# A change to a kernel

A Trainium2 kernel in Tile. Each change is traced through the code before it is run; then its result is given, and at the end why.

## The reference

~~~python
import numpy as np
import jax
import jax.numpy as jnp
def _softmax(x, axis=-1):
    return jax.nn.softmax(x, axis=axis)
def _gelu(x):
    return jax.nn.gelu(x, approximate=True)
def _silu(x):
    return jax.nn.silu(x)
def _sigmoid(x):
    return jax.nn.sigmoid(x)
def _layernorm(x, axis=-1, eps=1e-5):
    m = jnp.mean(x, axis=axis, keepdims=True)
    v = jnp.var(x, axis=axis, keepdims=True)
    return (x - m) / jnp.sqrt(v + eps)
def _scatter_add(tgt, idx, src, axis=0):
    return tgt.at[idx].add(src)
def _segment_sum(src, seg, n):
    return jax.ops.segment_sum(src, seg, n)
kernel_name = 'mk_adj_preln_d2_adj_512_650f68'
def setup_inputs(seed: int = 0):
    np.random.seed(seed)
    _w = jnp.asarray
    def _rec_inputs():
        import jax
        import jax.numpy as jnp
        _gk = jax.random.key(seed)
        x = -0.0005207 + 1.001 * jax.random.normal(jax.random.fold_in(_gk, 1), (2708, 512), jnp.float32)
        _w = (1.0 + jnp.arange(2708, dtype=jnp.float32)) ** -0.5
        _w = _w / _w.mean()
        _pij = jnp.clip(0.00590842 * _w[:, None] * _w[None, :], 0.0, 1.0)
        _a = jax.random.uniform(jax.random.fold_in(_gk, 2), (2708, 2708)) < _pij
        _af = _a.astype(jnp.float32)
        adj = _af
        return x, adj
    x, adj = _rec_inputs()
    def _L0_gnn_setup():
        import jax, jax.numpy as jnp
        import numpy as np
        NEG_INF = -10000000000.0
        LEAKY_ALPHA = 0.2
        key = jax.random.key(seed)
        k1, k2, k3, k4, k5 = jax.random.split(key, 5)
        N, F, H, D = (4096, 512, 8, 64)
        X = jax.random.normal(k1, (N, F), dtype=jnp.float32)
        A = jax.random.randint(k2, (N, N), 0, 2).astype(jnp.float32)
        W = jax.random.normal(k3, (H, F, D), dtype=jnp.float32) * (1.0 / np.sqrt(F))
        b = jnp.zeros((H, D), dtype=jnp.float32)
        a_self = jax.random.normal(k4, (H, D), dtype=jnp.float32) * (1.0 / np.sqrt(D))
        a_neigh = jax.random.normal(k5, (H, D), dtype=jnp.float32) * (1.0 / np.sqrt(D))
        return {'X': X, 'A': A, 'W': W, 'b': b, 'a_self': a_self, 'a_neigh': a_neigh}
    _L0_gnn_all = _L0_gnn_setup()
    _L0_gnn_in = {k: v for k, v in _L0_gnn_all.items() if k in ('W', 'b', 'a_self', 'a_neigh', )}
    del _L0_gnn_all
    def _L1_gnn_setup():
        import jax, jax.numpy as jnp
        import numpy as np
        N, D_IN, D_ATTN, STEPS, P_NUC, TAU = (4096, 512, 64, 2, 0.9, 1.0)
        LN_EPS = 1e-05
        def _xavier(key, shape):
            fan_in, fan_out = (shape[-2], shape[-1])
            lim = np.sqrt(6.0 / (fan_in + fan_out))
            return jax.random.uniform(key, shape, jnp.float32, -lim, lim)
        def _adj_from_feats(Xa, W1, W2, W3):
            Q = Xa @ W1
            K = Xa @ W3
            logits = Q @ W2 @ K.T / TAU
            idx = jnp.argsort(-logits, axis=1)
            vals = jnp.take_along_axis(logits, idx, axis=1)
            csum = jnp.cumsum(jax.nn.softmax(vals, axis=1), axis=1)
            k_i = jnp.sum(csum < P_NUC, axis=1) + 1
            ranks = jnp.arange(logits.shape[1])[None, :]
            keep_sorted = ranks < k_i[:, None]
            inv = jnp.argsort(idx, axis=1)
            keep = jnp.take_along_axis(keep_sorted, inv, axis=1)
            masked = jnp.where(keep, logits, -jnp.inf)
            return jax.nn.softmax(masked, axis=1)
        key = jax.random.key(seed)
        ks = jax.random.split(key, 9)
        return {'X': jax.random.normal(ks[0], (N, D_IN), jnp.float32), 'S': jax.random.uniform(ks[1], (N, N), jnp.float32), 'W1': _xavier(ks[2], (D_IN, D_ATTN)), 'W2': _xavier(ks[3], (D_ATTN, D_ATTN)), 'W3': _xavier(ks[4], (D_IN, D_ATTN)), 'U1': _xavier(ks[5], (STEPS, D_IN, D_IN)), 'U2': _xavier(ks[6], (STEPS, D_IN, D_IN)), 'U3': _xavier(ks[7], (STEPS, D_IN, D_IN)), 'gamma': jnp.ones((D_IN,), jnp.float32), 'beta': jnp.zeros((D_IN,), jnp.float32)}
    _L1_gnn_all = _L1_gnn_setup()
    _L1_gnn_in = {k: v for k, v in _L1_gnn_all.items() if k in ('W1', 'W2', 'W3', 'U1', 'U2', 'U3', 'gamma', 'beta', )}
    del _L1_gnn_all
    return {
        "x": x,
        "adj": adj,
        "L0_gnn_W": _L0_gnn_in["W"],
        "L0_gnn_b": _L0_gnn_in["b"],
        "L0_gnn_a_self": _L0_gnn_in["a_self"],
        "L0_gnn_a_neigh": _L0_gnn_in["a_neigh"],
        "L1_gnn_W1": _L1_gnn_in["W1"],
        "L1_gnn_W2": _L1_gnn_in["W2"],
        "L1_gnn_W3": _L1_gnn_in["W3"],
        "L1_gnn_U1": _L1_gnn_in["U1"],
        "L1_gnn_U2": _L1_gnn_in["U2"],
        "L1_gnn_U3": _L1_gnn_in["U3"],
        "L1_gnn_gamma": _L1_gnn_in["gamma"],
        "L1_gnn_beta": _L1_gnn_in["beta"],
    }
def reference(x, adj, L0_gnn_W, L0_gnn_b, L0_gnn_a_self, L0_gnn_a_neigh, L1_gnn_W1, L1_gnn_W2, L1_gnn_W3, L1_gnn_U1, L1_gnn_U2, L1_gnn_U3, L1_gnn_gamma, L1_gnn_beta):
    import jax
    import jax.numpy as jnp
    def _L0_gnn_ref(X, A, W, b, a_self, a_neigh):
        import jax, jax.numpy as jnp
        import numpy as np
        NEG_INF = -10000000000.0
        LEAKY_ALPHA = 0.2
        feats = jnp.einsum('nf,hfd->hnd', X, W)
        e_self = jnp.einsum('hnd,hd->hn', feats, a_self)
        e_neigh = jnp.einsum('hnd,hd->hn', feats, a_neigh)
        dense = e_self[:, :, None] + e_neigh[:, None, :]
        dense = jnp.where(dense >= 0, dense, LEAKY_ALPHA * dense)
        mask = NEG_INF * (1.0 - A)
        dense = dense + mask[None, :, :]
        attn = jax.nn.softmax(dense, axis=-1)
        out = jnp.einsum('hnm,hmd->hnd', attn, feats) + b[:, None, :]
        H, N, D = out.shape
        out = jnp.transpose(out, (1, 0, 2)).reshape(N, H * D)
        return jax.nn.relu(out)
    def _L1_gnn_ref(X, S, W1, W2, W3, U1, U2, U3, gamma, beta):
        import jax, jax.numpy as jnp
        import numpy as np
        N, D_IN, D_ATTN, STEPS, P_NUC, TAU = (4096, 512, 64, 2, 0.9, 1.0)
        LN_EPS = 1e-05
        def _xavier(key, shape):
            fan_in, fan_out = (shape[-2], shape[-1])
            lim = np.sqrt(6.0 / (fan_in + fan_out))
            return jax.random.uniform(key, shape, jnp.float32, -lim, lim)
        def _adj_from_feats(Xa, W1, W2, W3):
            Q = Xa @ W1
            K = Xa @ W3
            logits = Q @ W2 @ K.T / TAU
            idx = jnp.argsort(-logits, axis=1)
            vals = jnp.take_along_axis(logits, idx, axis=1)
            csum = jnp.cumsum(jax.nn.softmax(vals, axis=1), axis=1)
            k_i = jnp.sum(csum < P_NUC, axis=1) + 1
            ranks = jnp.arange(logits.shape[1])[None, :]
            keep_sorted = ranks < k_i[:, None]
            inv = jnp.argsort(idx, axis=1)
            keep = jnp.take_along_axis(keep_sorted, inv, axis=1)
            masked = jnp.where(keep, logits, -jnp.inf)
            return jax.nn.softmax(masked, axis=1)
        n = X.shape[0]
        S = S + jnp.eye(n, dtype=X.dtype)
        Rf = S / jnp.clip(S.sum(axis=1, keepdims=True), 1e-12)
        Rb = S / jnp.clip(S.sum(axis=0), 1e-12)[:, None]
        Xf, Xb, Xa = (X, X, X)
        Z = jnp.zeros_like(X)
        for s in range(STEPS):
            A = _adj_from_feats(Xa, W1, W2, W3)
            Xf = Rf @ Xf
            Xb = Rb @ Xb
            Xa = A @ Xa
            Z = Z + (Xf @ U1[s] + Xb @ U2[s] + Xa @ U3[s])
        Y = X + Z
        mu = Y.mean(axis=-1, keepdims=True)
        var = Y.var(axis=-1, keepdims=True)
        return (Y - mu) / jnp.sqrt(var + LN_EPS) * gamma + beta
    h = jnp.maximum(_layernorm(x, axis=-1), 0.0)
    x = x + _L0_gnn_ref(h, adj, L0_gnn_W, L0_gnn_b, L0_gnn_a_self, L0_gnn_a_neigh)
    h = jnp.maximum(_layernorm(x, axis=-1), 0.0)
    x = x + _L1_gnn_ref(h, adj, L1_gnn_W1, L1_gnn_W2, L1_gnn_W3, L1_gnn_U1, L1_gnn_U2, L1_gnn_U3, L1_gnn_gamma, L1_gnn_beta)
    return x
~~~

## The kernel

This version passes the check below. Parts that the changes do not touch are left out, as marked.

~~~python
import math
from contextlib import ExitStack
import concourse.bass as bass
import concourse.tile as tile
from concourse import mybir
from concourse.masks import make_identity
from concourse._compat import with_exitstack
F32 = mybir.dt.float32
BF16 = mybir.dt.bfloat16
I32 = mybir.dt.int32
U8 = mybir.dt.uint8
F32R = mybir.dt.float32r
AF = mybir.ActivationFunctionType
OP = mybir.AluOpType
AX = mybir.AxisListType
PSUM = bass.MemoryType.PSUM
# ... lines 17 to 21 left out
P = 128
LEAKY_ALPHA = 0.2
# ... lines 24 to 29 left out
ABOUT = (0.88, 1.0, 1.12)
# ... lines 31 to 58 left out
):
    nc = tc.nc
    N, D = x.shape
    H, _, DH = w_gat.shape
    DA = w1.shape[1]
    STEPS = u1.shape[0]
    assert D == H * DH == 512 and STEPS == 2 and DA == 64
    KD = D // P
    NT = -(-N // P)
    rows = [min(P, N - i * P) for i in range(NT)]
    cols = [slice(i * P, i * P + rows[i]) for i in range(NT)]
# ... lines 70 to 73 left out
    TG = 4
    tgroups = [list(range(g, min(g + TG, NT))) for g in range(0, NT, TG)]
    G = 2
    pairs = [list(range(g, min(g + G, NT))) for g in range(0, NT, G)]
    quads = [list(range(g, min(g + 2 * G, NT))) for g in range(0, NT, 2 * G)]
    dram = ctx.enter_context(tc.tile_pool(name="dram", bufs=1, space=DRAM))
    const = ctx.enter_context(tc.tile_pool(name="const", bufs=1))
# ... lines 81 to 90 left out
    en_d = dram.tile([H, N], F32, name="en_d")
    rank_d = dram.tile([NT * P], BF16, name="rank_d")
    ident = const.tile([P, P], F32, name="ident")
# ... lines 94 to 103 left out
    def moments(pool, src, pr):
        st = pool.tile([P, 6], F32, name="ln_st")
        mv = pool.tile([P, 2], F32, name="ln_mv")
        rs = pool.tile([P, 1], F32, name="ln_rs")
        nc.vector.bn_stats(st[:pr], src)
        nc.vector.bn_aggr(mv[:pr], st[:pr])
        nc.gpsimd.tensor_scalar(rs[:pr], mv[:pr, 1:2], LN_EPS, None, op0=OP.add)
        nc.gpsimd.tensor_tensor(rs[:pr], rs[:pr], nhalf[:pr], OP.pow)
        return mv[:pr, 0:1], rs[:pr]
    def transposed(pool, psum, src, pr, name):
        pt = psum.tile([P, KD, P], F32, name="t")
        for k in range(KD):
            nc.tensor.transpose(pt[:, k, :pr], src[:pr, k * P:(k + 1) * P], ident[:pr, :pr])
        dst = pool.tile([P, KD, P], F32, name=name)
        nc.scalar.copy(dst[:, :, :pr], pt[:, :, :pr])
        return dst
    kw = const.tile([P, KD, 2 * DA], F32, name="kw")
    def project(pool, pk, v_t, t, s):
        pr = rows[t]
        for k in range(KD):
            nc.tensor.matmul(pk[:, :pr], lhsT=kw[:, k, :], rhs=v_t[:, k, :pr], start=(k == 0), stop=(k == KD - 1))
        big = pool.tile([P, P], F32, name="kq_b")
        hl = pool.tile([P, 2, P], F32, name="kq_hl")
        if pr < P:
            nc.gpsimd.memset(hl, 0.0)
        nc.scalar.copy(hl[:, 1, :pr], pk[:, :pr])
        nc.scalar.mul(big[:, :pr], pk[:, :pr], 4097.0)
        high, x = hl[:, 0, :pr], hl[:, 1, :pr]
        nc.gpsimd.tensor_tensor(high, big[:, :pr], x, op=OP.subtract)
        nc.gpsimd.tensor_tensor(high, big[:, :pr], high, op=OP.subtract)
        nc.gpsimd.tensor_tensor(x, x, high, op=OP.subtract)
        nc.gpsimd.dma_start(out=kq_d[s][:, :, t * P:(t + 1) * P], in_=hl)
    def split_rows(pool, eng, x, t, to):
        pr = rows[t]
# ... lines 138 to 141 left out
        eng.tensor_tensor(hl[:pr, 1], x, hl[:pr, 0], op=OP.subtract)
        nc.gpsimd.dma_start(out=to[t * P:(t + 1) * P], in_=hl)
    C = 1.0 - LEAKY_ALPHA
    DV = DH + 1
    HG = 4
    hgroups = [list(range(g, min(g + HG, H))) for g in range(0, H, HG)]
    NB = -(-NT // TG)
    tchunks = []
    for c in range(NB):
        t0 = tchunks[-1][-1] + 1 if c else 0
        tchunks.append(list(range(t0, t0 + NT // NB + (c < NT % NB))))
    with ExitStack() as l0:
        big = l0.enter_context(tc.tile_pool(name="l0", bufs=1))
        fw = big.tile([P, NT, H, DV], F32, name="fw")
        kk = big.tile([P, NT, H], F32, name="kk")
        b_b = big.tile([P, D], F32, name="b_b")
        fsum = big.tile([P, D], F32, name="fsum")
        lone = big.tile([P, NT], F32, name="lone")
        lone_n = big.tile([P, NT], F32, name="lone_n")
        cpart = big.tile([P, NT, len(tchunks)], F32, name="cpart")
        nc.sync.dma_start(out=b_b, in_=row_bcast(b_gat, D))
        beta_b = big.tile([P, D], F32, name="beta_b")
# ... lines 164 to 169 stand in the diff
                    out=w_sb[:, k, :].rearrange("p (h d) -> p h d", h=H),
                    in_=w_gat[:, k * P:(k + 1) * P, :].rearrange("h p d -> p h d"),
                )
            wa = wp.tile([P, KD, 2 * H], F32, name="wa")
            for i, vec in enumerate((a_self, a_neigh)):
                v_b = pp.tile([P, D], F32, name="v_b")
                nc.sync.dma_start(out=v_b, in_=row_bcast(vec, D))
                for k in range(KD):
                    prod = pp.tile([P, D], F32, name="prod")
                    nc.vector.tensor_mul(prod, w_sb[:, k, :], v_b)
                    nc.vector.tensor_reduce(wa[:, k, i * H:(i + 1) * H],
                                            prod.rearrange("p (h d) -> p h d", h=H),
                                            axis=AX.X, op=OP.add)
            nc.sync.dma_start(out=kw[:, :, :DA], in_=w3.rearrange("(k p) a -> p k a", p=P))
            w1_sb = wp.tile([P, KD, DA], F32, name="w1_sb")
            w2_sb = wp.tile([DA, DA], F32, name="w2_sb")
            w1_t = wp.tile([DA, KD, P], F32, name="w1_t")
            nc.sync.dma_start(out=w1_sb, in_=w1.rearrange("(k p) a -> p k a", p=P))
            nc.sync.dma_start(out=w2_sb, in_=w2)
            pw_t = ps.tile([P, KD, P], F32, name="tp")[:DA]
            for k in range(KD):
                nc.tensor.transpose(pw_t[:, k], w1_sb[:, k], ident)
            nc.scalar.copy(w1_t, pw_t)
            pw = ps.tile([P, D], F32, name="pf")[:, :KD * DA].rearrange("p (k a) -> p k a", k=KD)
            for k in range(KD):
# ... lines 195 to 235 stand in the diff
            for k in range(KD):
                hsum_b = pp.tile([P, P], F32, name="hsum_b")
                nc.vector.tensor_copy(hsum_b, hsum[:, k:k + 1].to_broadcast([P, P]))
                nc.tensor.matmul(psum_f, lhsT=hsum_b, rhs=w_sb[:, k, :],
                                 start=(k == 0), stop=(k == KD - 1))
            nc.scalar.copy(fsum, psum_f)
        adjp = l0.enter_context(tc.tile_pool(name="l0adj", bufs=2))
        rbp = l0.enter_context(tc.tile_pool(name="l0r", bufs=2))
        tp = l0.enter_context(tc.tile_pool(name="l0t", bufs=10))
        work = l0.enter_context(tc.tile_pool(name="l0work", bufs=2))
        small = l0.enter_context(tc.tile_pool(name="l0small", bufs=3))
        halves = l0.enter_context(tc.tile_pool(name="l0halves", bufs=1))
        ps_o = l0.enter_context(tc.tile_pool(name="l0pso", bufs=6, space=PSUM))
        ps_t = l0.enter_context(tc.tile_pool(name="l0pst", bufs=1, space=PSUM))
        def row_sums(t):
            pr = rows[t]
            arow = adjp.tile([P, N], F32, name="arow", bufs=1)
            nc.sync.dma_start(out=arow[:pr], in_=adj[cols[t], :])
            nc.scalar.activation(arow[:pr], arow[:pr], AF.Copy, accum_out=rsum[:pr, t:t + 1])
            nc.gpsimd.tensor_scalar(lone[:pr, t:t + 1], rsum[:pr, t:t + 1], 0.0, None, op0=OP.is_equal)
            nc.gpsimd.tensor_scalar(lone_n[:pr, t:t + 1], lone[:pr, t:t + 1], float(N), None, op0=OP.mult)
        def shares(grp, n0, cw):
            r_b = rbp.tile([P, HG, 512], F32, name="r_b")
            nc.sync.dma_start(
                out=r_b[:, :len(grp), :cw],
# ... lines 261 to 283 stand in the diff
                    nc.vector.tensor_scalar(den[:pr, grp[0]:grp[-1] + 1], pn[:pr, :, DH],
                                            lone_n[:pr, t:t + 1], None, op0=OP.add)
                nc.vector.reciprocal(rden[:pr], den[:pr])
                for pn, grp in zip(pns, hgroups):
                    s = slice(grp[0], grp[-1] + 1)
                    nc.vector.scalar_tensor_tensor(o3[:pr, s, :], f3[:pr, s, :], lone[:pr, t:t + 1],
                                                   pn[:pr, :, :DH], op0=OP.mult, op1=OP.add)
                nc.gpsimd.tensor_mul(o3[:pr], o3[:pr], rden[:pr].unsqueeze(2).to_broadcast([pr, H, DH]))
                nc.gpsimd.tensor_add(o[:pr], o[:pr], b_b[:pr])
            def normed():
                xt, o = held
                nc.vector.scalar_tensor_tensor(o[:pr], o[:pr], 0.0, xt[:pr], op0=OP.max, op1=OP.add)
                held.extend(moments(small, o[:pr], pr))
                nc.gpsimd.tensor_add(xt[:pr], o[:pr], beta_b[:pr])
# ... lines 298 to 317 stand in the diff
            n0, n1 = tiles[0] * P, min((tiles[-1] + 1) * P, N)
            cw = n1 - n0
            r_bs = [shares(grp, n0, cw) for grp in hgroups[:1]]
            a_c = []
            for t in range(NT):
                pr = rows[t]
                a_c.append(adjp.tile([P, 512], F32, name="a_c", bufs=NT + 2))
                nc.sync.dma_start(out=a_c[t][:pr, :cw], in_=adj_t[cols[t], n0:n1])
# ... lines 326 to 329 left out
                nc.scalar.activation(s_c[:pr, :cw], a_c[t][:pr, :cw], AF.Copy,
                                     accum_out=cpart[:pr, t, ci:ci + 1])
                if t in tiles:
                    d = slice(t * P - n0, t * P - n0 + pr)
                    nc.gpsimd.tensor_tensor(s_c[:pr, d], s_c[:pr, d].bitcast(F32), ident[:pr, :pr], op=OP.add)
                nc.sync.dma_start(out=s_d[t * P:(t + 1) * P, n0:n0 + wide], in_=s_c[:, :wide].bitcast(F32))
            for t in tiles:
                row_sums(t)
# ... lines 338 to 344 stand in the diff
                        e = tp.tile([P, 512], F32, name="e")
                        nc.vector.scalar_tensor_tensor(e[:pr, :cw], r_b[:pr, i, :cw], kk[:pr, t, hd:hd + 1],
                                                       a_c[t][:pr, :cw], op0=OP.max, op1=OP.mult)
                        nc.tensor.matmul(po[i][:, :cw], lhsT=fw[:pr, t, hd, :], rhs=e[:pr, :cw],
                                         start=(t == 0), stop=(t == NT - 1))
                    for stage in later.pop(t, ()):
# ... lines 351 to 359 stand in the diff
        if NFULL:
            nc.vector.tensor_reduce(csum[:, :NFULL], cpart[:, :NFULL, :], axis=AX.X, op=OP.add)
        if NFULL < NT:
            nc.vector.tensor_reduce(csum[:rows[-1], NFULL:], cpart[:rows[-1], NFULL:, :], axis=AX.X, op=OP.add)
    for r, c0, c1 in [(P, 0, NFULL), (rows[-1], NFULL, NT)]:
        if c0 == c1:
            continue
        s = (slice(0, r), slice(c0, c1))
# ... lines 368 to 381 left out
    NA = len(ABOUT)
    down = const.tile([P, 1], F32, name="down")
    below_d = const.tile([P, P], BF16, name="below_d")
    with tc.tile_pool(name="ramps", bufs=1) as pool:
# ... lines 386 to 389 left out
        nc.vector.scalar_tensor_tensor(ones, across, 1.0, ident, op0=OP.mult, op1=OP.mult, accum_out=down)
        nc.vector.tensor_scalar(below_d, across, down, None, op0=OP.is_lt)
    class Logits:
# ... lines 393 to 395 left out
        def queries(self):
            _, small, _ = self.pools
            self.q = []
            for t in self.grp:
# ... lines 400 to 403 left out
                self.q.append(q)
        def products(self):
            wide, small, ps_l = self.pools
            for q, t in zip(self.q, self.grp):
                pr = rows[t]
                p = wide.tile([P, N], F32, name="p", bufs=4)
                for c0, c1 in chunks:
                    pl = ps_l.tile([P, 512], F32, name="t")
                    for i in range(2):
                        nc.tensor.matmul(pl[:, :c1 - c0], lhsT=q[:, i], rhs=self.keys[:, c0:c1],
                                         start=(i == 0), stop=(i == 1))
                    nc.scalar.copy(p[:pr, c0:c1], pl[:pr, :c1 - c0])
                self.p.append(p)
        def exp(self, looks=True):
            _, small, _ = self.pools
# ... lines 419 to 421 left out
            self.half = small.tile([P, G], F32, name="half")
            self.pts = small.tile([P, NA, 3, G], F32, name="pts")
            self.th = small.tile([P, NA, G], F32, name="th_a")
            self.thr, self.top, self.cap = (small.tile([P, G], F32, name=n) for n in ("thr", "top", "cap"))
            self.nth = small.tile([P, NA, G], F32, name="nth", bufs=1)
            self.above = small.tile([P, NA, G], F32, name="above", bufs=1)
            self.signs = small.tile([P, NA, G], F32, name="signs", bufs=1)
# ... lines 429 to 477 left out
    def search(lg, looked, early, late):
        (wide, small, _), grp, ps_, tot, thr, s = lg.pools, lg.grp, lg.p, lg.tot, lg.thr, lg.s
# ... lines 480 to 484 left out
        keep = [wide.tile([P, N], F32, name="keep") for _ in tiles]
# ... lines 486 to 572 left out
        left = vec("left")
# ... lines 574 to 614 left out
        def bisect():
# ... lines 616 to 631 left out
            half = junk.shape[1]
# ... lines 633 to 648 left out
        def finish(go):
# ... lines 650 to 708 left out
            v.tensor_tensor(over, den, cut, op=OP.subtract)
# ... lines 710 to 712 left out
        def branch(go):
# ... lines 714 to 728 left out
            for arm in tc.Switch({DVE: what}, (1 << G) + 1):
                if 0 < arm < 1 << G:
                    ties([x for x in tiles if arm >> x[0] & 1])
                elif arm == 1 << G and go == 0:
# ... lines 733 to 735 left out
                elif arm == 1 << G and go == 1:
# ... lines 737 to 739 left out
                elif arm == 1 << G:
# ... lines 741 to 743 left out
        rden = small.tile([P, G], F32, name="rden1")
        v.reciprocal(rden, den)
        return keep, rden
    for s in range(STEPS):
        last = s == STEPS - 1
        with ExitStack() as st:
            big = st.enter_context(tc.tile_pool(name=f"s{s}big", bufs=1))
            wide = st.enter_context(tc.tile_pool(name=f"s{s}wide", bufs=2))
            sp = st.enter_context(tc.tile_pool(name=f"s{s}sp", bufs=4 if last else 3))
            work = st.enter_context(tc.tile_pool(name=f"s{s}work", bufs=2))
            up = st.enter_context(tc.tile_pool(name=f"s{s}u", bufs=4))
            parts = None if last else st.enter_context(tc.tile_pool(name=f"s{s}parts", bufs=2))
            small = st.enter_context(tc.tile_pool(name=f"s{s}small", bufs=2))
            ps_t = st.enter_context(tc.tile_pool(name=f"s{s}pst", bufs=2, space=PSUM))
            ps_a = st.enter_context(tc.tile_pool(name=f"s{s}psa", bufs=2, space=PSUM))
            ps_s = st.enter_context(tc.tile_pool(name=f"s{s}pss", bufs=1, space=PSUM))
            va = big.tile([P, NT, D], F32, name="va")
            keys = big.tile([P, N], F32R, name="keys")
            h = (NT - NT % G - G) * P
            for c in (slice(0, h), slice(h, N)):
                for i in range(2):
                    nc.sync.dma_start(out=keys[i * DA:(i + 1) * DA, c].bitcast(F32), in_=kq_d[s][:DA, i, c])
            rank = big.tile([P, N], BF16, name="rank") if last else None
            def values():
                for t in range(NT):
                    nc.sync.dma_start(out=va[:rows[t], t, :], in_=(xa_d if last else va_d)[cols[t], :])
            if last:
                g_b = big.tile([P, D], F32, name="g_b")
                nc.sync.dma_start(out=g_b, in_=row_bcast(gamma, D))
            def part(half, b):
                if b // 2 >= len(quads):
                    return []
# ... lines 776 to 787 stand in the diff
                    nc.sync.dma_start(out=s_r[:, :w].bitcast(F32),
                                      in_=s_d[c * P:(c + 1) * P, quad[0] * P:quad[0] * P + w])
                    for j in range(len(quad)):
                        for h in range(2):
                            nc.tensor.matmul(half[j], lhsT=s_r[:, j * P:(j + 1) * P], rhs=hl[:, h],
                                             start=(c == 0 and h == 0), stop=(c == NT - 1 and h == 1))
                def scaled(t, ps, i, inv, to):
                    pr = rows[t]
                    x = work.tile([P, D], F32, name="xe")
                    nc.scalar.activation(x[:pr], ps[:pr], AF.Copy, scale=inv[:pr, t:t + 1])
                    nc.gpsimd.dma_start(out=xfb_d[i, cols[t], :], in_=x[:pr])
                    if not last:
                        split_rows(parts, nc.vector, x[:pr], t, to)
                steps += [lambda c=c: product(c) for c in cs]
                if last or not first:
                    for j, t in enumerate(quad):
                        if first or not last:
                            steps.append(lambda j=j, t=t: scaled(t, half[j], 0, rinv, fhl_d))
                        if not first:
                            steps.append(lambda j=j, t=t: scaled(t, half[j], 1, cinv, bhl_d))
                return steps
            def paced(steps, n):
                for step in steps[:n]:
                    step()
                del steps[:n]
            def diffused(grp):
                out_ = []
                for i in range(2):
                    for t in grp:
                        x = work.tile([P, D], F32, name=f"x{i}")
                        nc.sync.dma_start(out=x[:rows[t]], in_=xfb_d[i, cols[t], :])
                        out_.append(x)
                return out_[:len(grp)], out_[len(grp):]
            def attended(grp, keep, rden, fills, others, then):
                def turned(i, t, cs):
                    pr = rows[t]
                    pt = ps_t.tile([P, TG, P], F32, name="t")
                    at = work.tile([P, TG, P], F32, name="at")
                    for j, c in enumerate(cs):
                        nc.tensor.transpose(pt[:rows[c], j, :pr], keep[i][:pr, cols[c]], ident[:pr, :pr])
                    full = sum(rows[c] == P for c in cs)
                    for r, j0, j1 in ((P, 0, full), (rows[cs[-1]], full, len(cs))):
                        if j0 < j1:
                            nc.scalar.copy(at[:r, j0:j1, :pr], pt[:r, j0:j1, :pr])
                    return at
                steps = [(i, t, cs) for i, t in enumerate(grp) for cs in tgroups]
                at = turned(*steps[0])
                xa = []
                total = len(others)
                for n, (i, t, cs) in enumerate(steps):
                    pr = rows[t]
                    nxt = turned(*steps[n + 1]) if n + 1 < len(steps) else then()
                    if n >= 3:
                        paced(fills, 1 + i if last else 1 if n > 8 else 2)
                    if cs[0] == 0:
                        pa = ps_a.tile([P, D], F32, name="a")
                    for j, c in enumerate(cs):
                        nc.tensor.matmul(pa[:pr], lhsT=at[:rows[c], j, :pr], rhs=va[:rows[c], c, :],
                                         start=(c == 0), stop=(c == NT - 1))
                    if not last:
                        paced(others, 1 + i)
                    elif i or len(grp) == 1:
                        paced(others, (total + 10) // 13)
                    if cs[-1] == NT - 1:
                        xa.append(work.tile([P, D], F32, name="xa"))
                        nc.scalar.activation(xa[i][:pr], pa[:pr], AF.Copy, scale=rden[:pr, i:i + 1])
                        if not last:
                            nc.gpsimd.dma_start(out=xa_d[cols[t], :], in_=xa[i][:pr])
                    at = nxt
                return xa, at
            def turned_rows(grp, v):
                return [transposed(up, ps_t, v[i], rows[t], "v_t") for i, t in enumerate(grp)]
            def mixed(grp, v_t, xb, xa, others, fills):
                pz = [ps_a.tile([P, D], F32, name="a") for _ in grp]
                for n, u in enumerate((u1, u2, u3)):
                    nxt = turned_rows(grp, (xb, xa)[n]) if n < 2 else None
                    for k in range(KD):
                        u_k = up.tile([P, D], F32, name="u_k", bufs=4 if last else 3)
                        nc.sync.dma_start(out=u_k, in_=u[s, k * P:(k + 1) * P, :])
                        for i, t in enumerate(grp):
                            nc.tensor.matmul(pz[i][:rows[t]], lhsT=v_t[i][:, k, :rows[t]], rhs=u_k,
                                             start=(n == 0 and k == 0), stop=(n == 2 and k == KD - 1))
                        paced(others, 1)
                        if n < 2 and k < 3:
                            paced(fills, 1)
                    if n == 2 and not last:
                        for i, t in enumerate(grp):
                            project(small, ps_t.tile([P, 512], F32, name="t"), v_t[i], t, s + 1)
                    v_t = nxt
                out_ = []
                for i, t in enumerate(grp):
                    pr = rows[t]
                    y = work.tile([P, D], F32, name="yo")
                    nc.scalar.copy(y[:pr], pz[i][:pr])
                    z = work.tile([P, D], F32, name="xw", bufs=2) if last else va[:, t, :]
                    if last:
                        nc.sync.dma_start(out=z[:pr], in_=y_d[cols[t], :])
                    nc.gpsimd.tensor_tensor(y[:pr], y[:pr], z[:pr], op=OP.add)
                    if not last:
                        nc.gpsimd.dma_start(out=y_d[cols[t], :], in_=y[:pr])
                    out_.append((t, y))
                return out_
            def normed(t, y):
                pr = rows[t]
                mean, rs = moments(small, y[:pr], pr)
                xb = work.tile([P, D], F32, name="xw", bufs=2)
                nc.sync.dma_start(out=xb[:pr], in_=xb_d[cols[t], :])
                def rest():
                    nc.vector.scalar_tensor_tensor(y[:pr], y[:pr], mean, g_b[:pr], op0=OP.subtract, op1=OP.mult)
                    nc.vector.scalar_tensor_tensor(y[:pr], y[:pr], rs, xb[:pr], op0=OP.mult, op1=OP.add)
                    nc.gpsimd.dma_start(out=out[cols[t], :], in_=y[:pr])
                return rest
            def ranks():
                same = wide.tile([P, N], F32, name="keep")
                mask = wide.tile([P, N], F32, name="keep").bitcast(BF16)[:, :(NT + 1) * P]
                junk = wide.tile([P, -(-N // 4) * 2], F32, name="junk", bufs=1).bitcast(BF16)[:, :N]
# ... lines 904 to 909 left out
                for c0, c1 in chunks:
                    pl = ps_t.tile([P, 512], F32, name="t")
                    nc.tensor.matmul(pl[:, :c1 - c0], lhsT=ramp, rhs=keys[:, c0:c1], start=True, stop=True)
                    nc.scalar.copy(same[:, c0:c1], pl[:, :c1 - c0])
                for cs in tgroups:
                    pt = ps_t.tile([P, TG, P], F32, name="t")
                    for j, c in enumerate(cs):
                        nc.tensor.transpose(pt[:rows[c], j], same[:, cols[c]], ident)
                    full = [c for c in cs if rows[c] == P]
                    for r, c0, c1 in ((P, cs[0], cs[0] + len(full)), (rows[cs[-1]], cs[0] + len(full), cs[-1] + 1)):
                        if c0 < c1:
                            nc.scalar.copy(own[:r, c0:c1], pt[:r, c0 - cs[0]:c1 - cs[0], 0])
                def counted(ts):
                    for t in ts:
                        pr = rows[t]
# ... lines 925 to 929 left out
                def spread():
                    pt = ps_t.tile([P, TG, P], F32, name="t")
                    nc.tensor.transpose(pt[:NT, 0], rk, ident)
                    rk_t = small.tile([NT, P], BF16, name="rk_t", bufs=1)
                    nc.scalar.copy(rk_t, pt[:NT, 0])
                    nc.sync.dma_start(out=rank_d.rearrange("(t p) -> t p", p=P), in_=rk_t)
                    nc.sync.dma_start(out=rank, in_=row_bcast(rank_d, N))
# ... lines 937 to 939 left out
            pools = (wide, small, ps_t)
            NP = len(pairs)
            with tc.manual_schedule(engines={PE, ACT, DVE, SP}):
                counted, spread = ranks() if last else (None, None)
                lg = [Logits(pools, s, grp, keys, rank) for grp in pairs[:1]]
                lg[0].queries()
                lg[0].products()
                steps = lg[0].exp(looks=False)
                if last:
                    counted()
                for step in steps:
                    step()
                half = []
                lg += [Logits(pools, s, grp, keys, rank) for grp in pairs[1:2]]
                lg[1].queries()
                for step in part(half, 0):
                    step()
# ... lines 957 to 972 stand in the diff
                        return lambda: [rest() for rest in norms]
# ... lines 974 to 988 stand in the diff
                        for rest in norms:
                            rest()
                        late()
                if last:
                    for rest in [normed(t, y) for t, y in done]:
                        rest()
# ... lines 995 to 998 left out
def kernel(**inputs):
# ... lines 1000 to 1006 left out
    for name in _INS:
# ... lines 1008 to 1010 left out
        args.append(nc.dram_tensor(f"in_{name}_dram", a.shape, _mybir.dt.from_np(a.dtype), kind="ExternalInput").ap())
    for i, (shape, dtype) in enumerate(_OUTS):
        dt = _mybir.dt.from_np(_np.dtype(dtype))
        args.append(nc.dram_tensor(f"out_{i}_dram", shape, dt, kind="ExternalOutput").ap())
# ... lines 1015 to 1019 left out
~~~

## The check

Each version is built for the chip and then run in the instruction-level simulator with its race detector on. The run must end, and the outputs must be finite and agree with the reference within bounds. A version can fail by a data race, a semaphore race, a deadlock, NaN or inf, wrong values, a read of memory that it has not written, or a refusal by the build. The simulator fills memory that was never written with NaN and refuses most reads of bytes that still belong to an earlier tile. Tile gives a tile its slot at its first write; tiles of one tag take their slots in the order in which the code first writes them, while other ready work may be reordered; a deadlock over slots is found when the kernel is built.

## Change 1, to the kernel above

~~~diff
--- before.py
+++ after.py
@@ -164,6 +164,16 @@
         nc.sync.dma_start(out=beta_b, in_=row_bcast(beta, D))
         with tc.tile_pool(name="l0w", bufs=1) as wp, tc.tile_pool(name="l0p", bufs=2) as pp, \
                 tc.tile_pool(name="l0ps", bufs=2, space=PSUM) as ps:
+            def cleared(t):
+                pr = rows[t]
+                xt = pp.tile([P, D], F32, name="xt", bufs=3)
+                nc.sync.dma_start(out=xt[:pr], in_=x[cols[t], :])
+                h = pp.tile([P, D], F32, name="h", bufs=3)
+                mean, rs = moments(pp, xt[:pr], pr)
+                nc.vector.tensor_scalar(h[:pr], xt[:pr], mean, rs, op0=OP.subtract, op1=OP.mult)
+                nc.gpsimd.tensor_scalar(h[:pr], h[:pr], 0.0, None, op0=OP.max)
+                return h
+            hts = [cleared(t) for t in range(min(2, NT))]
             w_sb = wp.tile([P, KD, D], F32, name="w_sb")
             for k in range(KD):
                 nc.sync.dma_start(
@@ -195,41 +205,44 @@
                 nc.tensor.matmul(pw[:, k], lhsT=w1_t[:, k], rhs=w2_sb, start=True, stop=True)
             nc.scalar.copy(kw[:, :, DA:], pw)
             hs = wp.tile([P, KD, NT], F32, name="hs")
-            r_t = wp.tile([H, N], F32, name="r_t")
             for t in range(NT):
                 pr = rows[t]
-                xt = pp.tile([P, D], F32, name="xt", bufs=3)
-                nc.sync.dma_start(out=xt[:pr], in_=x[cols[t], :])
-                h = pp.tile([P, D], F32, name="h")
-                mean, rs = moments(pp, xt[:pr], pr)
-                nc.vector.tensor_scalar(h[:pr], xt[:pr], mean, rs, op0=OP.subtract, op1=OP.mult)
-                nc.gpsimd.tensor_scalar(h[:pr], h[:pr], 0.0, None, op0=OP.max)
+                h = hts[t]
                 pt = ps.tile([P, KD, P], F32, name="tp")
                 h_t = pp.tile([P, KD, P], F32, name="h_t")
                 for k in range(KD):
                     nc.tensor.transpose(pt[:, k, :pr], h[:pr, k * P:(k + 1) * P], ident[:pr, :pr])
+                if t + 2 < NT:
+                    hts.append(cleared(t + 2))
                 for k in range(KD):
                     nc.scalar.activation(h_t[:, k, :pr], pt[:, k, :pr], AF.Copy,
                                          accum_out=hs[:, k, t:t + 1])
                 pf = ps.tile([P, D], F32, name="pf")
-                pe = ps.tile([P, H], F32, name="pe")
-                pr_t = ps.tile([H, P], F32, name="pr_t")
-                for k in range(KD):
-                    nc.tensor.matmul(pe[:pr], lhsT=h_t[:, k, :pr], rhs=wa[:, k, H:],
-                                     start=(k == 0), stop=(k == KD - 1))
-                for k in range(KD):
-                    nc.tensor.matmul(pr_t[:, :pr], lhsT=wa[:, k, :H], rhs=h_t[:, k, :pr],
-                                     start=(k == 0), stop=(k == KD - 1))
+                pe = ps.tile([P, 2 * H], F32, name="pe")
                 for k in range(KD):
                     nc.tensor.matmul(pf[:pr], lhsT=h_t[:, k, :pr], rhs=w_sb[:, k, :],
                                      start=(k == 0), stop=(k == KD - 1))
-                nc.scalar.activation(fw[:pr, t, :, DH], pe[:pr], AF.Exp)
-                nc.scalar.activation(kk[:pr, t, :], pe[:pr], AF.Exp, scale=-C)
-                nc.scalar.activation(r_t[:, cols[t]], pr_t[:, :pr], AF.Exp, scale=C)
+                for k in range(KD):
+                    nc.tensor.matmul(pe[:pr], lhsT=h_t[:, k, :pr], rhs=wa[:, k, :],
+                                     start=(k == 0), stop=(k == KD - 1))
+                nc.scalar.activation(fw[:pr, t, :, DH], pe[:pr, H:], AF.Exp)
+                nc.scalar.activation(kk[:pr, t, :], pe[:pr, H:], AF.Exp, scale=-C)
+                if t % TG == 0:
+                    es = pp.tile([P, TG, H], F32, name="es")
+                    if t + TG > NT or rows[min(t + TG, NT) - 1] < P:
+                        nc.gpsimd.memset(es, 0.0)
+                nc.scalar.copy(es[:pr, t % TG, :], pe[:pr, :H])
+                if t % TG == TG - 1 or t == NT - 1:
+                    pr_t = ps.tile([TG * H, P], F32, name="pr_t")
+                    nc.tensor.transpose(pr_t, es.rearrange("p t h -> p (t h)"), ident)
+                    r_t = pp.tile([TG * H, P], F32, name="r_t")
+                    nc.scalar.activation(r_t, pr_t, AF.Exp, scale=C)
+                    for j in range(t % TG + 1):
+                        c = t - t % TG + j
+                        nc.sync.dma_start(out=en_d[:, cols[c]], in_=r_t[j * H:(j + 1) * H, :rows[c]])
                 nc.vector.tensor_mul(fw[:pr, t, :, :DH],
                                      pf[:pr].rearrange("p (h d) -> p h d", h=H),
                                      fw[:pr, t, :, DH:].to_broadcast([pr, H, DH]))
-            nc.sync.dma_start(out=en_d, in_=r_t)
             hsum = wp.tile([P, KD], F32, name="hsum")
             nc.vector.tensor_reduce(hsum, hs, axis=AX.X, op=OP.add)
             psum_f = ps.tile([P, D], F32, name="pf")
@@ -261,23 +274,23 @@
                 in_=bass.AP(tensor=en_d.tensor, offset=en_d.offset + grp[0] * N + n0,
                             ap=[[0, P], [N, len(grp)], [1, cw]]))
             return r_b
-        def finished(t, o_t, c0):
+        def finished(t, o_t, c0, bank):
             pr = rows[t]
             f3 = fsum.rearrange("p (h d) -> p h d", h=H)
             pns, held = [], []
             def turned():
-                xt = work.tile([P, D], F32, name="xt0")
+                xt = work.tile([P, D], F32, name="xt0", bufs=3)
                 nc.sync.dma_start(out=xt[:pr], in_=x[cols[t], :])
                 held.append(xt)
                 for g, grp in enumerate(hgroups):
-                    pn = ps_t.tile([P, 512], F32, name=f"pn{g}")
+                    pn = bank(g)
                     pns.append(pn[:, :HG * DV].rearrange("p (h d) -> p h d", h=HG))
                     for i, hd in enumerate(grp):
                         nc.tensor.transpose(pns[g][:pr, i, :], o_t[:, hd, c0:c0 + pr], ident[:DV, :DV])
             def shared():
                 den = small.tile([P, H], F32, name="den")
                 rden = small.tile([P, H], F32, name="rden")
-                o = work.tile([P, D], F32, name="o")
+                o = work.tile([P, D], F32, name="o", bufs=3)
                 held.append(o)
                 o3 = o.rearrange("p (h d) -> p h d", h=H)
                 for pn, grp in zip(pns, hgroups):
@@ -298,20 +311,20 @@
                 nc.gpsimd.dma_start(out=xb_d[cols[t], :], in_=xt[:pr])
             def cleared():
                 _, o, mean, rs = held
-                v = work.tile([P, D], F32, name="v")
+                v = work.tile([P, D], F32, name="v", bufs=3)
                 held.append(v)
                 nc.vector.tensor_scalar(o[:pr], o[:pr], mean, rs, op0=OP.subtract, op1=OP.mult)
                 nc.scalar.activation(v[:pr], o[:pr], AF.Relu)
                 nc.gpsimd.dma_start(out=va_d[cols[t], :], in_=v[:pr])
             def asked():
                 v = held[4]
-                pt = ps_t.tile([P, 512], F32, name="pn0").rearrange("p (k d) -> p k d", k=KD)
+                pt = bank(0).rearrange("p (k d) -> p k d", k=KD)
                 for k in range(KD):
                     nc.tensor.transpose(pt[:, k, :pr], v[:pr, k * P:(k + 1) * P], ident[:pr, :pr])
-                v_t = work.tile([P, KD, P], F32, name="v_t", bufs=1)
+                v_t = work.tile([P, KD, P], F32, name="v_t", bufs=2)
                 nc.scalar.copy(v_t[:, :, :pr], pt[:, :, :pr])
                 split_rows(halves, nc.gpsimd, v[:pr], t, vhl_d)
-                project(halves, ps_t.tile([P, 512], F32, name="pn1"), v_t, t, 0)
+                project(halves, bank(1), v_t, t, 0)
             return [turned, shared, normed, cleared, asked]
         later = {}
         for ci, tiles in enumerate(tchunks):
@@ -338,7 +351,7 @@
             r_bs += [shares(grp, n0, cw) for grp in hgroups[1:]]
             o_t = work.tile([DV, H, 512], F32, name="o_t", bufs=1)
             for grp, r_b in zip(hgroups, r_bs):
-                po = [ps_o.tile([DV, 512], F32, name="po") for _ in grp]
+                po = [ps_o.tile([P, 512], F32, name="po")[:DV] for _ in grp]
                 for t in range(NT):
                     pr = rows[t]
                     for i, hd in enumerate(grp):
@@ -351,9 +364,14 @@
                         stage()
                 for i, hd in enumerate(grp):
                     nc.scalar.copy(o_t[:, hd, :cw], po[i][:, :cw])
+            final = ci == len(tchunks) - 1
             for i, t in enumerate(tiles):
-                for n, stage in enumerate(finished(t, o_t, t * P - n0)):
-                    later.setdefault(i * 5 + n, []).append(stage)
+                if final:
+                    bank = lambda g: ps_o.tile([P, 512], F32, name="po")
+                else:
+                    bank = lambda g: ps_t.tile([P, 512], F32, name=f"pn{g}")
+                for n, stage in enumerate(finished(t, o_t, t * P - n0, bank)):
+                    later.setdefault(n if final else i * 5 + n, []).append(stage)
         for n in sorted(later):
             for stage in later[n]:
                 stage()
@@ -776,12 +794,12 @@
                 quad = quads[b // 2]
                 first = b % 2 == 0
                 w = len(quad) * P
-                if last or first:
-                    half[:] = [ps_s.tile([P, D], F32, name=f"q{i}") for i in range(len(quad))]
                 hl_d = (fhl_d if first else bhl_d) if last else vhl_d
                 cs = range(NT) if last else range(0, NT // 2) if first else range(NT // 2, NT)
                 steps = []
                 def product(c):
+                    if c == 0:
+                        half[:] = [ps_s.tile([P, D], F32, name=f"q{i}") for i in range(len(quad))]
                     hl = sp.tile([P, 2, D], F32R, name="hl", bufs=3)
                     nc.sync.dma_start(out=hl.bitcast(F32), in_=hl_d[c * P:(c + 1) * P])
                     s_r = sp.tile([P, 2 * G * P], F32R, name="s_r")
@@ -957,16 +975,22 @@
                 values()
                 done = []
                 ready = None
+                looks, left = [], []
                 for g in range(-1, NP):
                     fills = []
                     if g + 2 < NP:
                         lg[g + 2].products()
+                    paced(looks, len(looks))
                     if g + 3 < NP:
                         lg.append(Logits(pools, s, pairs[g + 3], keys, rank))
                         lg[g + 3].queries()
                     norms = [normed(t, y) for t, y in done] if last else []
                     done = []
-                    others = part(half, g + 2)
+                    rows_in = []
+                    if g >= 0:
+                        left.append(lambda g=g: rows_in.extend(diffused(pairs[g])))
+                    others = left + part(half, g + 2)
+                    left = []
                     def early(g=g):
                         if g + 2 < NP:
                             fills.extend(lg[g + 2].exp())
@@ -974,15 +998,19 @@
                     def late(g=g):
                         if g >= 0:
                             keep, rden = ready
-                            xf, xb = diffused(pairs[g])
-                            xa, v_t = attended(pairs[g], keep, rden, fills, others, lambda: turned_rows(pairs[g], xf))
-                            done.extend(mixed(pairs[g], v_t, xb, xa, others, fills))
-                        elif last:
+                            if g:
+                                paced(others, 1)
+                            xa, v_t = attended(pairs[g], keep, rden, fills, others, lambda: turned_rows(pairs[g], rows_in[0]))
+                            done.extend(mixed(pairs[g], v_t, rows_in[1], xa, others, fills))
+                            paced(others, len(others))
+                            paced(fills, len(fills))
+                            return
+                        if last:
                             spread()
-                        if g < 0:
-                            paced(fills, len(fills))
-                        paced(others, len(others))
-                        paced(fills, len(fills))
+                        paced(fills, 5 + G * NA)
+                        paced(others, NT if last else NT - NT // 2)
+                        looks.extend(fills)
+                        left.extend(others)
                     if g + 1 < NP:
                         ready = search(lg[g + 1], g >= 0, early, late)
                     else:
~~~

### Trace

1. The hunks in order.
 - New `cleared(t)` in the setup pools. It uses `xt` (bufs 3), `h` (now bufs 3) and the `moments` tags in `pp`, and is called for t = 0, 1 first.
 - Setup loop. `pe` becomes [P, 16] and `pr_t` becomes [32, 128]. New `es` and `r_t` live in `pp`, `wp`'s 10832-byte `r_t` goes, and `en_d` is written in column slices.
 - `finished` takes `bank`. `xt0`, `o` and `v` get 3 buffers and `v_t` gets 2.
 - `po` is allocated at 128 partitions. The final chunk's stages are grouped by stage and use `po` banks.
 - `half[:]` is allocated inside `product(0)`.
 - The step loop gains `looks`, `left` and `rows_in`, and `late` is rewritten.

2. Sizes: N = 2708, so NT = 22 and `rows[21]` = 20. NB = 6, and `tchunks` has sizes 4,4,4,4,3,3, the last being tiles 19, 20, 21. NP = 11. There are six `quads`, the last of two tiles.

3. Are three `h` slots enough? `hts` holds h0 and h1. At t = 0 the transposes read h0, then `cleared(2)` writes the third slot. At t = 1, `cleared(3)` takes h0's slot, whose last readers were the transposes of t = 0, written earlier. At t = 19, `cleared(21)` is made; at 20 and 21 `if t + 2 < NT` is false. `hts[t]` always exists. `mv` and `rs` are consumed inside `cleared`, so their two slots suffice. The definition of `nhalf` is in left-out lines; `const` setup precedes this block.

4. Setup PSUM: tags `tp`, `pf`, `pe`, `pr_t`, two buffers each, make 8 banks, as before. `pe`'s group closes at k = 3 and `pf`'s group has its own bank, so no `start` clears another open group.

5. Are the halves of `pe` the right way round? `wa[:, k, i * H:(i + 1) * H]` puts `a_self` in 0:8 and `a_neigh` in 8:16. The old `pe` used `wa[:, k, H:]`, now `pe[:pr, H:]`. The old `pr_t` used `:H`, now `pe[:pr, :H]` goes to `es`. Values are unchanged, computed with operands exchanged and then transposed.

6. Does the transpose read unwritten bytes of `es`? For t = 0..19 the groups are 0-3, ..., 16-19, all 128 rows, and every slot `t % TG` is written. At t = 20, `t + TG > NT` holds, so `memset(es, 0.0)` covers columns 2, 3 and the rows past 20 of column 1. The copies for 20 and 21 follow. The transpose at t = 21 reads initialised bytes. The out shape is [32, 128] for a [128, 32] input with the full `ident`. The `Exp` writes all of `r_t`, starting at partition 0, legal for ScalarE. The DMA takes partitions `j * H:(j + 1) * H`, where partition j*8+h is head h of tile c. That matches `"p t h -> p (t h)"`. The last group has `t % TG + 1` = 2 trips, with widths 128 and 20. All 2708 columns of `en_d` are written exactly once.

7. Is the read of `en_d` in `shares` ordered? It names `en_d.tensor`, and the writes name the same DRAM tile, so the accesses overlap on one tracked tensor. There are now 22 writers in place of one. DMAs on a queue do not order each other's completion; Tile records accesses per tile, makes the read depend on the writers it overlaps, and emits the semaphores. Closed.

8. Space in the attention part. The growth is 3 x 2048 for `xt0`, `o`, `v` and 2048 for `v_t`: 8 KiB. The larger printed tiles: `l0` about 53300, `arow` 10832, `a_c` 24 x 2048 = 49152, `r_b` 16384, `e` 20480, `work` 6144 x 3 + 4096 + 16384 = 38912. Together these are about 189060. `s_c`, the split tiles and part of `const` are in left-out lines, so the exact total cannot be formed. With a plausible 15 KB for them, and the smaller printed tiles on top, it stays below 210000 against about 212,800. This remains a small risk. PSUM is 6 `po` plus `pn0` and `pn1`, 8 banks; [P, 512] F32 is still one bank.

9. Can `later` mix old and final entries? Earlier chunks use keys `i * 5 + n` up to 19, and the first group loop of the next chunk pops every t from 0 to 21. At the final chunk the dictionary is empty. It then holds keys 0..4 with three stages each.

10. Slots in the final tail. Three `turned` take 6 `po` banks, one per slot. They read `o_t`, whose heads come from ACT copies that also free the last `po` tiles. Three `xt0`, `o` and `v` are live at once, with three slots each. `ln_mv` and `ln_rs` stay live from `normed` to `cleared` for three tiles, and `small` has bufs 3. The three `asked` need 6 banks, freed by the `shared` reads. `halves` with one buffer is used one tile at a time. Had this chunk four tiles, the fourth would have to wait for slots; it has three by step 2. Is `bank` bound late? It is passed as a parameter of `finished`, so each stage keeps its own lambda. Closed.

11. `half[:]` in `product(0)`. In step s = 0 a quad's first part has c in 0..10 and allocates; the second has 11..21 and continues the same banks. In the last step each part has c in 0..21 and allocates at its own c = 0. `scaled` reads `half[j]` when called. Could a leftover `scaled` see new banks? `others = left + part(...)` keeps leftovers ahead of the new `product(0)`, and `paced` takes from the front. The tiles change only after those reads.

12. Loop at g = -1. `others` is part 1. In step 0 it has 11 products and 8 `scaled`; `NT - NT // 2` = 11 leaves the 8. In the last step it has 22 products and 4 `scaled`; 22 leaves 4. At g = 0, `left` is those plus the `rows_in` lambda, then part 2.

13. Is `rows_in[0]` filled before `then()`? `then` runs at n = 11, before that trip's pacing. Step 0 has paced 6 x 1 + 5 x 2 = 16 and needs 9. In the last step, total = 4 + 1 + 22 + 4 = 31, giving 41 // 13 = 3 per trip on n = 6..10: 15, and 5 are needed. For g >= 1, `left` holds only the lambda, and `if g: paced(others, 1)` runs it first. At g = 10 `others` is just the lambda and is also run. `rows_in` is rebound each iteration, but the lambda is consumed in the same one.

14. Are the `xfb_d` rows written before `diffused`? Pairs 0 and 1 need parts 0 and 1, whose `scaled` precede the lambda. Pair 2 needs parts 2 and 3, drained at g = 0 and g = 1 by `paced(others, len(others))`. Pair 10 needs parts 10 and 11, made at g = 8 and 9. The DRAM dependency runs from ACT to the DMA to the SP load, each issued earlier, so no cycle forms under the manual order.

15. `looks`: at g = -1 the fills of `lg[1]` past the first 11 are deferred. At g = 0 `lg[2].products()` comes first and needs two `p` slots of four. `lg[0]` released its two, its search being written before. Then all `looks` run before `search(lg[1], True, ...)`. `lg[2].exp()` comes only in the later `early`, so the one-buffer tags `nth`, `above`, `signs` are still first written in order. The bodies of these steps are left out. For g >= 1 the same fills already run beside live `keep` tiles, so the new place adds no overlap with those.

16. Weighing: no printed line leads to a fault. The riskiest new access is `rows_in[0]` inside `then()` at g = 0, closed by the counts 16 against 9 and 15 against 5. The second is the final tail's slots, closed by the three-tile chunk. What remains is the partly hidden SBUF total and the unseen look steps. The forecast is that the version passes.

Verdict before the run: it passes the check (chance of passing: 87 in 100).

### Result

The version passed the check. It also gave the right result on a Trainium2 chip.

## Why change 1 passed

A near version produced NaN or inf:

~~~text
NonfiniteError: xfb_d_69 has 65536 nan elements, 100%
~~~

From that version to this one:

~~~diff
--- before.py
+++ after.py
@@ -987,4 +987,7 @@
                     norms = [normed(t, y) for t, y in done] if last else []
                     done = []
+                    rows_in = []
+                    if g >= 0:
+                        left.append(lambda g=g: rows_in.extend(diffused(pairs[g])))
                     others = left + part(half, g + 2)
                     left = []
@@ -996,7 +999,8 @@
                         if g >= 0:
                             keep, rden = ready
-                            xf, xb = diffused(pairs[g])
-                            xa, v_t = attended(pairs[g], keep, rden, fills, others, lambda: turned_rows(pairs[g], xf))
-                            done.extend(mixed(pairs[g], v_t, xb, xa, others, fills))
+                            if g:
+                                paced(others, 1)
+                            xa, v_t = attended(pairs[g], keep, rden, fills, others, lambda: turned_rows(pairs[g], rows_in[0]))
+                            done.extend(mixed(pairs[g], v_t, rows_in[1], xa, others, fills))
                             paced(others, len(others))
                             paced(fills, len(fills))
~~~

The easiest place to break is the deferred work at `g = -1`. In step 0, part 1 has 11 products and 8 `scaled` steps. `paced(others, NT if last else NT - NT // 2)` runs the 11 products, and `left.extend(others)` carries the 8 `scaled` steps over. Those steps are the first to write `xfb_d`, for tiles 0 to 3.

The near version called `xf, xb = diffused(pairs[g])` at the head of `late`. At `g = 0` none of the 8 had been written, so its loads read unwritten DRAM. The message fits: `xfb_d_69 has 65536 nan elements, 100%`, and 128 x 512 = 65536 is one row tile. That it is tile 0's load is likely; the message does not name the tile.

This version appends `rows_in.extend(diffused(pairs[g]))` to `left` behind the leftovers, and `paced` takes from the front. `rows_in[0]` is first read inside `then()` at n = 11, after 6 + 10 = 16 steps have run; 9 are needed. In the last step 5 x 3 = 15 have run and 5 are needed. For `g >= 1`, `if g: paced(others, 1)` runs the lambda at once.

The rule comes from the code and the check: Tile can order a load only behind writes already in program order, and the simulator fills unwritten memory with NaN.

The trace in hindsight. Steps 12 to 14 decided it: 8 leftover `scaled` steps, the lambda behind them, 16 run against 9 needed and 15 against 5. These are the lines in which the near version differs. Steps 3, 8 and 15 leaned on left-out lines: where `nhalf` is set, the SBUF total with its "plausible 15 KB", and the bodies of the look steps. The pass settles that the build found space and that the moved `looks` do no harm in the simulator. The chip run gave the right result as well.

To carry over. When a change carries queued producer steps into a later loop trip, check that each DRAM read of their output is queued behind them, and count the steps paced before the first use of what was read.
